# A change to a kernel

A Trainium2 kernel in raw Bass. Each change is traced through the code before it is run; then its result is given, and at the end why.

## The inputs

The reference program's inputs, by name, type and shape:

~~~text
x: float32 [8, 1024, 512]
cond_1024: float32 [8, 512]
L0_cond_Wqkv: float32 [512, 1536]
L0_cond_bqkv: float32 [1536]
L0_cond_Wproj: float32 [512, 512]
L0_cond_bproj: float32 [512]
L0_cond_W1: float32 [512, 2048]
L0_cond_b1: float32 [2048]
L0_cond_W2: float32 [2048, 512]
L0_cond_b2: float32 [512]
L0_cond_Wt: float32 [512, 3072]
L0_cond_bt: float32 [3072]
L0_cond_g1: float32 [512]
L0_cond_be1: float32 [512]
L0_cond_g2: float32 [512]
L0_cond_be2: float32 [512]
L1_cond_w_proj: float32 [1024, 512]
L1_cond_b_proj: float32 [1024]
L1_cond_rms_weight: float32 [512]
~~~

## The kernel

This version passes the check below. Parts that the changes do not touch are left out, as marked.

~~~python
import collections
import numpy as np
from contextlib import ExitStack
import concourse.bass as bass
from concourse import mybir
def build_block(nc, t, out):
    fp32 = mybir.dt.float32
    fp32r = mybir.dt.float32r
    ALU = mybir.AluOpType
    ACT = mybir.ActivationFunctionType
    AX = mybir.AxisListType
    B, L, D = t["x"].shape
    P = 128
    H, HD = 16, 32
    MLP = t["W1"].shape[1]
    KD = D // P
    KM = MLP // P
    CH = 512
    NCH = L // CH
    TT = CH // P
    NG = H * HD // P
    GH = P // HD
    KT = L // P
    LN_EPS, RMS_EPS, Q_EPS = 1e-5, 1e-6, 1e-5
    SCALE = float(HD) ** -0.5
    ROUND = 12582912.0
    NC = B * NCH
    RAW = 3 * D // 2
    WR = t["w_projT"].shape[1] // P
    BT, GAMMA, BETA, BQK, B1 = 0, (24, 32), (28, 36), 40, 48
    GATE1, GATE1_BIAS, GATE2, GATE2_BIAS, RMS_SCALE, RMS_SHIFT = range(6)
    PARTS = 3 * HD
    ROWS = PARTS + 2
    NU = B * NG * NCH
    NGRP = B * NG
    PER_B = NG * NCH
    N_MAX = GH * TT * NCH
    ORDER = ("ssgmmmssmsmawVVsslmmsmmsVmsmsmsmsmsmsVV!ssmsmsm"
             "smmsmsmtsrpmsVDVVjsjnsmmjjmsjjmjjsmmjsmssmjsmjj")
    POOL_ORDER = "-6-3A-7B51"
    LAST = KT - 1
    LEAD = N_MAX - ORDER.split("!")[0].count("m")
    PV_LAG = 2
    ROTATING = 4
    PAIRS = {"A": (0, 1), "B": (2, 3)}
    PROJ_LAG = PER_B + 1
    EARLY = N_MAX + 1 + LEAD
    LAST_ORDER = ("sss" + "J" * 12 + "sVVee" + "sJsJsJsJVdD" + "sJsJsJsJVd" * 6 + "J" * 8 + "Vd")
    LEFT = list(range(NU - 1 - PROJ_LAG, B * KT))
    HB = 2
    NPC = KM // HB
    TR, SIDE, MM = (0, 1), 2, (3, 4, 5, 6, 7)
    SMAX, ST, PV_BANK, SPARE = (0, 1, 2), (3, 4, 5), 6, 7
    ACC, TR2, UP = (0, 1, 2, 3), (4, 5), (6, 7)
    whole = ExitStack()
    with whole:
        def sem(name):
            return whole.enter_context(nc.semaphore(name))
        def sems(name, n):
            return [sem(f"{name}{i}") for i in range(n)]
        ALIGN, COARSE = 32, 512
        holes = [[-(-nc.sbuf_base // ALIGN) * ALIGN, nc.sbuf_top // ALIGN * ALIGN]]
        class Region:
            def __init__(self, top=False):
                self.spans, self.top = [], top
            def __call__(self, name, shape, dt=fp32, coarse=False):
                size = -(-int(np.prod(shape[1:])) * 4 // ALIGN) * ALIGN
                step = COARSE if coarse or dt is fp32r and size >= 2048 else ALIGN
                if self.top:
                    fits = [(x, (x[1] - size) // step * step) for x in reversed(holes)]
                else:
                    fits = [(x, -(-x[0] // step) * step) for x in holes]
                fits = [(x, at) for x, at in fits if x[0] <= at and at + size <= x[1]]
                assert fits, f"no room for {name}: {size} bytes, holes {holes}"
                hole, at = fits[0]
                if self.top:
                    self.spans.append((at, hole[1]))
                    hole[1] = at
                else:
                    self.spans.append((hole[0], at + size))
                    hole[0] = at + size
                return nc.alloc_sbuf_tensor_at(name, shape, dt, offset=at)
            def close(self):
                cuts = sorted([list(x) for x in self.spans] + [x for x in holes if x[0] < x[1]])
                holes[:] = []
                for lo, hi in cuts:
                    if holes and holes[-1][1] == lo:
                        holes[-1][1] = hi
                    else:
                        holes.append([lo, hi])
        keep = Region()
        ident = keep("ident", [P, P], coarse=True)
        ones = keep("ones", [P, HD])
        cols = keep("cols", [P, 64])
        ln_scale = keep("ln_scale", [P, 2, KD, B])
        ln_shift = keep("ln_shift", [P, 2, KD, B])
        stats2 = keep("stats2", [P, TT, 6])
        moments2 = keep("moments2", [P, TT, 2])
        inv_std2 = keep("inv_std2", [P, TT])
        gelu_probe = keep("gelu_probe", [P, 1])
        exp_probe = keep("exp_probe", [P, 1])
        s1 = Region()
        x_in = s1("x_in", [P, TT, D])
        xT_bufs = [s1(f"xT_in{i}", [P, KD, CH], coarse=True) for i in range(2)]
        xn = xT_bufs[0]
        wqkv_hi = s1("wqkv_hi", [P, KD, 3 * D], fp32r)
        wqkv_lo = s1("wqkv_lo", [P, KD, 3 * D], fp32r)
        h_full = [s1(f"h_full{i}", [P, CH]) for i in range(2)]
        spread = s1("spread", [P, 2 * CH])
        packed = s1("packed", [P, 2, TT])
        hT = [(s1(f"hT_hi{i}", [P, KD, CH], fp32r), s1(f"hT_lo{i}", [P, KD, CH], fp32r))
              for i in range(2)]
        qk_out = [s1(f"qk_out{i}", [P, 2, CH], fp32r) for i in range(3)]
        v_out = [s1(f"v_out{i}", [P, D]) for i in range(3)]
        bv = s1("bv", [P, D])
        stats = s1("stats", [P, TT, 6])
        moments = s1("moments", [P, TT, 2])
        inv_std = s1("inv_std", [P, TT])
        s0 = Region()
        wt = [s0(f"wt{i}", [P, KD, 3 * D]) for i in range(2)]
        wqkv_raw = [s0(f"wqkv_raw{i}", [P, RAW]) for i in range(KD)]
        condT = s0("condT", [P, KD, B])
        siluT = s0("siluT", [P, KD, HD])
        ln_rows = s0("ln_rows", [P, 2, D])
        fold = s0("fold", [P, B])
        row_bias = s0("row_bias", [B, 2, D])
        rows = s0("rows", [B, 2, D])
        ln_cols = s0("ln_cols", [P, 2, 2, KD])
        s0.close()
        sq = Region()
        wp = sq("wp", [P, KD, WR * P])
        wq_tmp = [sq(f"wq_tmp{i}", [P, D]) for i in range(2)]
        cq = sq("cq", [B, D])
        cq_tmp = sq("cq_tmp", [B, D])
        cqT = sq("cqT", [P, KD, HD])
        small = sq("small", [P, 16])
        ones_sq = sq("ones_sq", [P, P])
        out_bias = sq("out_bias", [B, 3, D])
        emb = sq("emb", [B, 2, D])
        sq.close()
        early = Region(top=True)
        wproj_region = Region(top=True)
        k_stack = [early("k_stack0", [ROWS, GH, L], fp32r)]
        q_stack = [None, early("q_stack1", [ROWS, GH, CH], fp32r)]
        v_group = [early("v_group0", [P, KT, P], coarse=True)]
        q_stack[0] = early("q_stack0", [ROWS, GH, CH], fp32r)
        max_part = early("max_part", [P, N_MAX])
        max_q = early("max_q", [P, GH * TT])
        negmax_hi = early("negmax_hi", [GH * TT, P], fp32r)
        negmax_lo = early("negmax_lo", [GH * TT, P], fp32r)
        probs_own = [early("probs0", [P, GH, CH], coarse=True)]
        wproj_hi = wproj_region("wproj_hi", [P, KD, D], fp32r)
        wproj_lo = wproj_region("wproj_lo", [P, KD, D], fp32r)
        s1.close()
        s2 = Region()
        project_region = Region(top=True)
        k_stack.append(s2("k_stack1", [ROWS, GH, L], fp32r))
        q_stack.append(s2("q_stack2", [ROWS, GH, CH], fp32r))
        probs_own += [s2(f"probs{kt}", [P, GH, CH], coarse=True) for kt in range(1, KT - ROTATING)]
        probs_round = [s2(f"probs_round{i}", [P, GH, CH], coarse=True) for i in range(ROTATING)]
        v_group.append(s2("v_group1", [P, KT, P], coarse=True))
        attn = [s2("attn_other", [P, NG, L]), project_region("attn_last", [P, NG, L])]
        attn_hi = [project_region(f"attn_hi{i}", [P, NG, P], fp32r) for i in range(2)]
        attn_lo = [project_region(f"attn_lo{i}", [P, NG, P], fp32r) for i in range(2)]
        gated = [project_region(f"gated{i}", [P, D]) for i in range(2)]
        gates = [s2("gates_other", [P, D]), project_region("gates_last", [P, D])]
        den_turned = project_region("den_turned", [P, CH])
        den_inv = project_region("den_inv", [P, CH // HD])
        weighted = [project_region(f"weighted{i}", [P, CH]) for i in range(2)]
        last = Region(top=True)
        gate1_bias = last("gate1_bias", [P, D])
        s2.close()
        early.close()
        s3 = Region()
        w_raw_region = Region(top=True)
        w_raw = [w_raw_region(f"w_raw{i}", [P, HB * D]) for i in range(3)]
        x1 = [last("x1_0", [P, TT, D])]
        xn_mlp = last("xn2", [P, TT, D], coarse=True)
        w1_hi, w1_lo, w2_hi, w2_lo = [], [], [], []
        def piece_buffers(count):
            for n in range(len(w1_hi), len(w1_hi) + count):
                w1_hi.append(s3(f"w1_hi{n}", [P, KD, HB * P], fp32r))
                w1_lo.append(s3(f"w1_lo{n}", [P, KD, HB * P], fp32r))
                w2_hi.append(s3(f"w2_hi{n}", [P, HB, D], fp32r))
                w2_lo.append(s3(f"w2_lo{n}", [P, HB, D], fp32r))
        piece_buffers(NPC // 2)
        h_hi = s3("h2_hi", [P, KD, CH], fp32r)
        h_lo = s3("h2_lo", [P, KD, CH], fp32r)
        g_full = [s3(f"g_full{i}", [P, CH]) for i in range(2)]
        work = [s3(f"work{i}", [P, CH]) for i in range(2)]
        g_parts = [s3(f"g_parts{i}", [P, 2, CH], fp32r) for i in range(3)]
        rows3 = s3("rows3", [P, 4, D])
        square_sum = s3("square_sum", [P, TT])
        wproj_region.close()
        project_region.close()
        piece_buffers(NPC - NPC // 2)
        w_raw_region.close()
        x1.append(s3("x1_1", [P, TT, D]))
        y_out = [s3(f"y_out{i}", [P, D]) for i in range(2)]
        rms_eps = s3("rms_eps", [P, 1])
        rms_root = s3("rms_root", [P, TT + 1])
        psum = whole.enter_context(nc.psum_tensor("psum", [P, 8, 512], fp32))
        qk_dram = nc.dram_tensor("qk_parts", (B, 2, 2 * D, L), fp32, kind="Internal").ap()
        v_dram = nc.dram_tensor("v_rows", (B, L, D), fp32, kind="Internal").ap()
        gated_dram = nc.dram_tensor("gated_attention", (B, L, D), fp32, kind="Internal").ap()
        stat_dram = nc.dram_tensor("token_stats", (NC, 2 * CH), fp32, kind="Internal").ap()
        rows_dram = nc.dram_tensor("cond_rows", (6, B, D), fp32, kind="Internal").ap()
        pool_const, pool_wsplit, pool_ones = sem("pool_const"), sem("pool_wsplit"), sem("pool_ones")
        pool_pad, dve_fold, pe_rows, act_rows = (sem("pool_pad"), sem("dve_fold"), sem("pe_rows"),
                                                 sem("act_rows"))
# ... lines 211 to 231 left out
        pe_st, act_exp, pe_pv, act_weighted = (sem("pe_st"), sem("act_exp"), sem("pe_pv"),
                                               sem("act_weighted"))
        pe_merged = sem("pe_merged")
        pool_sum, pe_den, dve_turned, dve_recip, dve_spread, dve_attn = (
            sem("pool_sum"), sem("pe_den"), sem("dve_turned"), sem("dve_recip"),
            sem("dve_spread"), sem("dve_attn"))
# ... lines 238 to 242 left out
        a_pair = {"A": sem("a_pair01"), "B": sem("a_pair23")}
# ... lines 244 to 260 left out
        def bank1(n):
            return MM[(n + 3) % 5]
        def side_step(c, j):
            return None if c == 0 or j in (1, 2) else (c - 1) * 6 + {0: 0}.get(j, j - 2)
        def feature_at(c, j):
            if c == NC - 1:
                return None
            return ({1: 0, 3: 1, 5: 2, 6: 3} if c else {3: 0, 4: 1, 6: 2, 7: 3}).get(j)
        def side_load(step):
            return {10: 2, 11: 3, 13: 5, 14: 6, 15: 7, 16: 8, 58: 43}.get(step)
        def side_part(step):
            if step is None or step < 10:
                return None
            return step - 8 if step < 13 else step - 14 if step >= 19 else None
        def piece_of(n):
            return (n + 1) * P > RAW
        def wp_piece(r):
            k, part = divmod(r, WR // KD)
            return wp[:, k, part * D:(part + 1) * D]
        def probs(u, kt):
            if kt < KT - ROTATING:
                return probs_own[kt]
            return probs_round[(u + kt) % ROTATING]
        POOL_STEPS = [(what, POOL_ORDER[i - 1:i] == "-") for i, what in enumerate(POOL_ORDER)
                      if what != "-"]
        SUMS = ([int(w) for w, before in POOL_STEPS if w.isdigit() and not before]
                + [int(w) for w, before in POOL_STEPS if w.isdigit() and before])
        MERGED = [to for _, to in PAIRS.values()]
        LAST_SUMS = [kt for kt in SUMS if kt not in MERGED]
        def sums_done(u, kt):
            return len(SUMS) * u + (LAST_SUMS if u == NU - 2 else SUMS).index(kt) + 1
        def sp_stage1(sp):
            sp.dma_start(condT[:, :, :], t["condT"]).then_inc(a_cond, 16)
# ... lines 294 to 313 left out
            def load_wt_part(k):
                sp.dma_start(wt[1][:, k, :], wt_view[:, k, 3 * D:6 * D]).then_inc(a_wt[1], 16)
# ... lines 316 to 367 left out
        def load_xT_part(sp, c, k):
            b, half = divmod(c, NCH)
            sp.dma_start(xT_bufs[c % 2][:, k, :],
                         t["xT"][b, k * P:(k + 1) * P, half * CH:(half + 1) * CH]
                         ).then_inc(a_xT[c % 2], 16)
        def load_x_part(sp, c, i):
            b, half = divmod(c, NCH)
            sp.dma_start(x_in[:, i, :], t["x"][b, half * CH:(half + 1) * CH, :]
                         .rearrange("(p t) d -> p t d", t=TT)[:, i, :]).then_inc(a_x, 16)
        def store_stats(sp, c):
            sp.wait_ge(dve_mean, c)
            sp.wait_ge(act_sqrt1, c + 1)
            sp.dma_start(stat_dram[c].rearrange("(v p t) -> p v t", v=2, t=TT),
                         packed[:, :, :]).then_inc(a_stat, 16)
        def load_stats(sp, c):
            sp.wait_ge(a_stat, 16 * c)
            if c >= 2:
                sp.wait_ge(dve_full, c * KD)
            sp.dma_start(spread[:, :], stat_dram[c].partition_broadcast(P)).then_inc(a_spread, 16)
        def x_chunk(c):
            b, half = divmod(c, NCH)
            return t["x"][b, half * CH:(half + 1) * CH, :].rearrange("(t p) d -> p t d", p=P)
# ... lines 390 to 418 left out
        def load_wp_part(sp, k):
            sp.dma_start(wp[:, k, :], t["w_projT"][k * P:(k + 1) * P, :]).then_inc(a_wp, 16)
# ... lines 421 to 437 left out
        def load_keys(sp, G, parts=(0, 1, 2)):
            b, g = divmod(G, NG)
            at = D + g * P
            for n in parts:
                part = n % 2
                sp.dma_start(
                    k_stack[G % 2][n * HD:(n + 1) * HD, :, :].bitcast(fp32),
                    qk_dram[b, part, at:at + P, :].rearrange("(h d) t -> d h t", h=GH)
                ).then_inc(a_k[G % 2], 16)
        def load_values(sp, G):
            b, g = divmod(G, NG)
            sp.dma_start(v_group[G % 2][:, :, :],
                         v_dram[b, :, g * P:(g + 1) * P].rearrange("(k p) f -> p k f", p=P)
                         ).then_inc(a_vg[G % 2], 16)
        def load_q(sp, u):
            G, h = divmod(u, NCH)
            b, g = divmod(G, NG)
            for n, part in enumerate((0, 0, 1)):
                sp.dma_start(
                    q_stack[u % 3][n * HD:(n + 1) * HD, :, :].bitcast(fp32),
                    qk_dram[b, part, g * P:(g + 1) * P, h * CH:(h + 1) * CH]
                    .rearrange("(h d) t -> d h t", h=GH)).then_inc(a_q[u % 3], 16)
        def send_max(sp, u):
            sp.wait_ge(dve_neghi, u + 1)
            sp.wait_ge(dve_smax, ring_of_send(u) + 1)
            if u >= 3:
                sp.wait_ge(pe_st, (u - 2) * 32)
            for n, m in enumerate((negmax_hi, negmax_lo)):
                sp.dma_start(q_stack[u % 3][PARTS + n:PARTS + n + 1, :, :].bitcast(fp32),
                             m[:, :].bitcast(fp32)).then_inc(a_m[u % 3], 16)
        def ring_of_send(u):
            if u == 0:
                return N_MAX
            return N_MAX * (u + 1) + u
        def three_pass(pe, dst, terms, between=None):
            last = None
            for n, (lh, ll, rh, rl) in enumerate(terms):
                if between:
                    between()
                pe.matmul(dst, lh, rh, start=n == 0, stop=False)
                pe.matmul(dst, lh, rl, start=False, stop=False)
                last = pe.matmul(dst, ll, rh, start=False, stop=n == len(terms) - 1)
            return last
# ... lines 481 to 496 left out
        def pe_norm_vectors(pe, half):
            pe.wait_ge(dve_fold, 1)
            for n in range(2):
                pe.wait_ge(act_rows, 2 * half + (n + 1 if half == 0 else 2))
                for f in range(KD):
                    j = n * KD + f
                    i = pe.matmul(psum[:, SIDE, j * B:(j + 1) * B],
                                  ln_rows[:, n, f * P:(f + 1) * P], fold[:, :], start=True,
                                  stop=True)
            i.then_inc(pe_side, 1)
        def pe_features(pe, f):
            if f == 0:
                pe.wait_ge(dve_xn, 1)
            if f >= 2:
                pe.wait_ge(dve_full, f - 1)
            for i in range(TT):
                tr = pe.transpose(psum[:, TR[f % 2], i * P:(i + 1) * P],
                                  xn[:, i, f * P:(f + 1) * P], ident[:, :])
            tr.then_inc(pe_feat, 1)
# ... lines 516 to 551 left out
            def __init__(self):
                self.n, self.turn = 0, 0
        def bank_plan():
# ... lines 555 to 560 left out
            for u in range(NU - 1):
                tile = u - PROJ_LAG
                for what in ORDER:
                    if what == "!" or what == "m" and maxima < NU * N_MAX:
                        turns.append(free.popleft())
# ... lines 566 to 580 left out
        TURNS, DENS, PRODUCTS, COPIES = bank_plan()
        TAIL_DEN = PRODUCTS[LEFT[0] - 1][0]
        LAST_DEN, *LEFT_BANKS = [bank for bank in (*SMAX, SPARE) if bank != TAIL_DEN]
        LEFT_BANKS.append(TAIL_DEN)
        def pe_maximum(pe, at):
# ... lines 586 to 589 left out
            G = u // NCH
# ... lines 591 to 602 left out
        def pe_send_max(pe, at, u):
            bank, freed, count = TURNS[at.turn]
            pe.wait_ge(freed, count)
            pe.wait_ge(dve_gather, u + 1)
            pe.transpose(psum[0:GH * TT, bank, 0:P], max_q[:, :],
                         ident[:, :]).then_inc(pe_smax, 1)
            at.turn += 1
# ... lines 610 to 616 left out
            def early():
                if at.n < N_MAX + LEAD:
                    pe_maximum(pe, at)
# ... lines 620 to 711 left out
        def act_sqrt(act, c):
            act.wait_ge(dve_norm1, 4 * (c + 1))
            if c > 1:
                act.wait_ge(a_stat, 16 * (c - 1))
            act.activation(packed[:, 1, :] if c else inv_std[:, :], inv_std[:, :],
                           ACT.Sqrt).then_inc(act_sqrt1, 1)
        def act_norm_rows(act, half, n):
            act.wait_ge(pe_rows, 2 * half + n + 1)
            if half:
                act.wait_ge(pe_side, 1)
            act.activation(ln_rows[:, n, :], psum[:, SIDE if half else MM[2 + n], :],
                           ACT.Copy).then_inc(act_rows, 1)
        def act_split_wqkv(act, n, k):
            act.wait_ge(a_wraw[k], 16 * (n + 1))
            act.activation(wqkv_hi[:, k, n * RAW:(n + 1) * RAW], wqkv_raw[k][:, :],
                           ACT.Copy).then_inc(act_wsplit, 1)
        def act_feature(act, c, f):
            n = c * KD + f
            if n == 0:
                act.wait_ge(side_free, 1)
            act.wait_ge(dve_full, n + 1)
            if c >= 2 and f == 0:
                act.wait_ge(pe_proj1, (c - 1) * 12)
            act.activation(hT[c % 2][0][:, f, :], h_full[n % 2][:, :], ACT.Identity,
                           bias=ln_shift[:, 0, f, c // NCH:c // NCH + 1]).then_inc(act_feat, 1)
# ... lines 737 to 759 left out
        def dve_normalise(dve):
            dve.wait_ge(act_sqrt1, 1)
            for i in range(TT):
                s = dve.tensor_scalar(xn[:, i, :], x_in[:, i, :], moments[:, i, 0:1],
                                      inv_std[:, i:i + 1], ALU.subtract, ALU.mult)
            s.then_inc(dve_xn, 1)
        def dve_norm_columns(dve, half):
            bt_at = BT + half * 3 * KD
            shift, scale = cols[:, bt_at:bt_at + KD], cols[:, bt_at + KD:bt_at + 2 * KD]
            gamma, beta = (cols[:, at:at + KD] for at in (GAMMA[half], BETA[half]))
            first, second = ln_cols[:, half, 0, :], ln_cols[:, half, 1, :]
            dve.wait_ge(a_vec, 16)
            dve.scalar_tensor_tensor(first, scale, 1.0, gamma, ALU.add, ALU.mult)
            dve.scalar_tensor_tensor(second, scale, 1.0, beta, ALU.add,
                                     ALU.mult).then_inc(dve_lncols, 1)
            dve.wait_ge(dve_lncols, 2 * half + 1)
            dve.tensor_tensor(second, second, shift, ALU.add).then_inc(dve_lncols, 1)
        def dve_norm_vectors(dve, half):
            def wide(x):
                return x.unsqueeze(2).to_broadcast([P, KD, B])
            def part(n):
                return (psum[:, SIDE, n * KD * B:(n + 1) * KD * B]
                        .rearrange("p (k b) -> p k b", k=KD))
# ... lines 783 to 820 left out
        def dve_feature_lo(dve, c, f):
            n = c * KD + f
            if c >= 2 and f == 0:
                dve.wait_ge(pe_proj1, (c - 1) * 12)
            dve.wait_ge(act_feat, n + 1)
            b = c // NCH
            dve.scalar_tensor_tensor(hT[c % 2][1][:, f, :], h_full[n % 2][:, :],
                                     ln_shift[:, 0, f, b:b + 1],
                                     hT[c % 2][0][:, f, :].bitcast(fp32), ALU.add,
                                     ALU.subtract).then_inc(dve_lo, 1)
        def dve_fold_rows(dve, out, bias, n, bank=SIDE):
            for k in range(KD):
                if k:
                    dve.wait_ge(dve_part, n * (KD - 1) + k)
                i = dve.tensor_tensor(out, psum[k * HD:k * HD + B, bank, :], out if k else bias,
                                      ALU.add)
                i.then_inc(dve_part if k < KD - 1 else side_free, 1)
# ... lines 838 to 955 left out
        def dve_send_max(dve, at, u):
            dve.wait_ge(pe_smax, at.turn + 1)
            if u:
                dve.wait_ge(a_m[(u - 1) % 3], 32 * ((u - 1) // 3 + 1))
            bank = TURNS[at.turn][0]
            dve.tensor_scalar(negmax_hi[:, :], psum[0:GH * TT, bank, 0:P], -1.0, None,
                              ALU.mult).then_inc(dve_neghi, 1)
            dve.wait_ge(dve_neghi, u + 1)
            dve.scalar_tensor_tensor(negmax_lo[:, :], psum[0:GH * TT, bank, 0:P], -1.0,
                                     negmax_hi[:, :].bitcast(fp32), ALU.mult,
                                     ALU.subtract).then_inc(dve_smax, 1)
            at.turn += 1
# ... lines 968 to 982 left out
            def early(count):
                for _ in range(count):
                    if at.n < N_MAX + LEAD:
                        dve_maximum(dve, at)
# ... lines 987 to 1050 left out
        def sp_attention(sp):
# ... lines 1052 to 1056 left out
            for u in range(NU - 1):
# ... lines 1058 to 1071 left out
                values = 0
                for what in ORDER:
                    if what == "!":
                        send_max(sp, u + 1)
# ... lines 1076 to 1085 left out
        def load_gates(sp, b):
            sp.dma_start(gates[b % 2][:, :],
                         rows_dram[GATE1, b].partition_broadcast(P)).then_inc(a_g[b % 2], 16)
        def store_gated(sp, n):
            b, i = divmod(n, KT)
            sp.wait_ge(dve_gated, n + 1)
            sp.dma_start(gated_dram[b, i * P:(i + 1) * P, :],
                         gated[n % 2][:, :]).then_inc(a_gated[n % 2], 16)
        def pe_score(pe, u, kt, h):
            G = u // NCH
            n = (u * KT + kt) * GH + h
            if kt == 0 and h == 0:
                pe.wait_ge(a_m[u % 3], 32 * (u // 3 + 1))
                pe.wait_ge(pool_ones, min(G, 1) + 1)
            if n >= 3:
                pe.wait_ge(act_exp, n - 2)
            else:
                pe.wait_ge(dve_evict1, NC * 12 - 4 + n)
            pe.matmul(psum[:, ST[n % 3], :], k_stack[G % 2][0:ROWS, h, kt * P:(kt + 1) * P],
                      q_stack[u % 3][0:ROWS, h, :], start=True, stop=True).then_inc(pe_st, 1)
        def pe_values(pe, u, kt):
            G = u // NCH
# ... lines 1108 to 1119 left out
        def pe_denominators(pe, u):
            if u == NU - 2:
                bank = TAIL_DEN
            else:
                bank, freed, count = DENS[u]
                pe.wait_ge(freed, count)
            pe.wait_ge(pool_sum, sums_done(u, (LAST_SUMS if u == NU - 2 else SUMS)[-1]))
            for h in range(GH):
                i = pe.matmul(psum[h * HD:(h + 1) * HD, bank, :], ones[:, :],
                              probs(u, KT - ROTATING)[:, h, :], start=u < NU - 2, stop=True)
            i.then_inc(pe_den, 1)
# ... lines 1131 to 1146 left out
        def pe_project(pe, n, bank):
            for m in range(3 * KD):
                pe_project_product(pe, n, bank, m)
        def pe_attention(pe, at):
            for u in range(NU - 1):
                scores, values, products = 0, 0, 0
                for what in ORDER:
                    if what == "s":
                        pe_score(pe, u, *divmod(scores, GH))
# ... lines 1156 to 1161 left out
                        if values >= PV_LAG:
                            pe_values(pe, u, values - PV_LAG)
                        elif u:
                            pe_values(pe, u - 1, values - PV_LAG + KT)
                        values += 1
                    elif what == "D" and u:
                        pe_denominators(pe, u - 1)
                    elif what == "j" and u - PROJ_LAG >= 0:
                        bank, freed, count = PRODUCTS[u - PROJ_LAG]
                        if products == 0:
                            pe.wait_ge(freed, count)
                        pe_project_product(pe, u - PROJ_LAG, bank, products)
                        products += 1
        def act_project(act, n):
            b, i = divmod(n, KT)
            if b < B - 1:
                act.wait_ge(dve_attn, PER_B * (b + 1))
            else:
                act.wait_ge(dve_attn, NU - 1 if i < KT // 2 else NU)
            if n >= 2:
                act.wait_ge(pe_proj2, n - 1)
            act.activation(attn_hi[n % 2][:, :, :], attn[b % 2][:, :, i * P:(i + 1) * P],
                           ACT.Copy).then_inc(act_ahi, 1)
        def act_copy_high(act, n):
            bank, freed, count = COPIES[n]
            act.wait_ge(freed, count)
            act.wait_ge(act_ahi, n + 1)
            act.activation(psum[:, bank, :], attn_hi[n % 2][:, :, :].bitcast(fp32)
                           .rearrange("p g t -> p (g t)"), ACT.Copy).then_inc(act_hicopy, 1)
        def act_weigh(act, u):
            act.wait_ge(pe_pv, KT * (u + 1))
            if u >= 2:
                act.wait_ge(dve_attn, u - 1)
            act.activation(weighted[u % 2][:, :], psum[:, PV_BANK, :],
                           ACT.Copy).then_inc(act_weighted, 1)
        def act_wait_for_stage1(act, kt):
            if kt == 0:
                act.wait_ge(pool_wprojlo, 1)
            elif kt == 1:
                act.wait_ge(pe_proj1, NC * 12)
            elif kt == 4:
                act.wait_ge(dve_evict1, NC * 12)
                for i in range(3):
                    act.wait_ge(a_qk[i], 16 * ((NC * 8 + 2 - i) // 3))
                    act.wait_ge(a_v[i], 16 * ((NC * 4 + 2 - i) // 3))
        def act_wait_for_buffer(act, u, kt):
            if kt >= KT - ROTATING:
                before = KT - ROTATING + (kt + 1) % ROTATING
                act.wait_ge(pe_pv, KT * (u - 1) + before + 1)
                if before == KT - ROTATING:
                    act.wait_ge(pe_den, u)
                else:
                    act.wait_ge(pool_sum, sums_done(u - 1, before))
            else:
                act.wait_ge(pe_pv, KT * (u - 1) + kt + 1)
                if kt % 2 and u == NU - 1:
                    act.wait_ge(pe_merged, MERGED.index(kt) + 1)
                elif kt % 2:
                    act.wait_ge(pool_sum, sums_done(u - 1, kt))
                else:
                    act.wait_ge(a_pair["AB"[kt // 2]], 16 * u)
        def act_exponential(act, u, kt, h):
            if h == 0 and u == 0:
                act_wait_for_stage1(act, kt)
            elif h == 0:
                act_wait_for_buffer(act, u, kt)
            n = (u * KT + kt) * GH + h
            act.wait_ge(pe_st, n + 1)
            act.activation(probs(u, kt)[:, h, :], psum[:, ST[n % 3], :],
                           ACT.Exp, scale=SCALE).then_inc(act_exp, 1)
        def act_attention(act):
            for u in range(NU - 1):
                tile = u - PROJ_LAG
                scores = 0
                for what in ORDER:
                    if what == "s":
                        act_exponential(act, u, *divmod(scores, GH))
                        scores += 1
                    elif what == "w" and u:
                        act_weigh(act, u - 1)
                    elif what == "a" and tile >= 0:
                        act_project(act, tile)
                        act_copy_high(act, tile)
                        if u == NU - 2:
                            act_project(act, LEFT[0])
        def den_bank(u):
            return LAST_DEN if u == NU - 1 else TAIL_DEN if u == NU - 2 else DENS[u][0]
        def dve_turn(dve, u):
            if u == 0:
                dve.wait_ge(pe_proj1, NC * 12)
                dve.wait_ge(dve_evict1, NC * 12)
                for i in range(3):
                    dve.wait_ge(a_qk[i], 16 * ((NC * 8 + 2 - i) // 3))
                    dve.wait_ge(a_v[i], 16 * ((NC * 4 + 2 - i) // 3))
            dve.wait_ge(pe_den, u + 1)
            if u:
                dve.wait_ge(dve_recip, u)
            dve.transpose(den_turned[:, :], psum[:, den_bank(u), :]).then_inc(dve_turned, 1)
        def dve_recip_columns(dve, u):
            dve.wait_ge(dve_turned, u + 1)
            if u:
                dve.wait_ge(dve_spread, u)
            dve.reciprocal(den_inv[:, :], den_turned[:, :].rearrange("p (n q) -> p n q", q=HD)
                           [:, :, 0]).then_inc(dve_recip, 1)
        def dve_spread_columns(dve, u):
            dve.wait_ge(dve_recip, u + 1)
            dve.transpose(psum[:, den_bank(u), :].rearrange("p (n q) -> p n q", q=HD),
                          den_inv[:, :].unsqueeze(2).to_broadcast([P, CH // HD, HD])
                          ).then_inc(dve_spread, 1)
        def dve_normalise_attention(dve, u):
            G, half = divmod(u, NCH)
            b, g = divmod(G, NG)
            dve.wait_ge(dve_spread, u + 1)
            dve.wait_ge(act_weighted, u + 1)
            if u % PER_B == 0 and b >= 2:
                dve.wait_ge(act_ahi, 8 * (b - 1))
                dve.wait_ge(dve_alo, 8 * (b - 1))
            dve.tensor_tensor(attn[b % 2][:, g, half * CH:(half + 1) * CH], weighted[u % 2][:, :],
                              psum[:, den_bank(u), :], ALU.mult).then_inc(dve_attn, 1)
        def dve_gate(dve, n, bank):
            b = n // KT
            dve.wait_ge(pe_proj2, n + 1)
            if n % KT == 0:
                dve.wait_ge(a_g[b % 2], 16 * (b // 2 + 1))
            if n >= 2:
                dve.wait_ge(a_gated[n % 2], 16 * (n // 2))
            dve.tensor_tensor(gated[n % 2][:, :], psum[:, bank, :], gates[b % 2][:, :],
                              ALU.mult).then_inc(dve_gated, 1)
        def dve_project(dve, n):
            b, i = divmod(n, KT)
            dve.wait_ge(act_hicopy, n + 1)
            if n >= 2:
                dve.wait_ge(pe_proj2, n - 1)
            dve.tensor_tensor(attn_lo[n % 2][:, :, :], attn[b % 2][:, :, i * P:(i + 1) * P],
                              psum[:, COPIES[n][0], :].rearrange("p (g t) -> p g t", g=NG),
                              ALU.subtract).then_inc(dve_alo, 1)
        def dve_attention(dve, at):
            for u in range(NU - 1):
                for what in ORDER:
                    if what == "m":
                        dve_maximum(dve, at)
                    elif what == "!":
                        dve_send_max(dve, at, u + 1)
                    elif what == "g" and u - PROJ_LAG >= 1:
                        dve_gate(dve, u - PROJ_LAG - 1, PRODUCTS[u - PROJ_LAG - 1][0])
                    elif what == "t" and u:
                        dve_turn(dve, u - 1)
                    elif what == "r" and u:
                        dve_recip_columns(dve, u - 1)
                    elif what == "p" and u:
                        dve_spread_columns(dve, u - 1)
                    elif what == "n" and u:
                        dve_normalise_attention(dve, u - 1)
                    elif what == "l" and u - PROJ_LAG >= 0:
                        dve_project(dve, u - PROJ_LAG)
        def pool_project(pool, n):
            b, i = divmod(n, KT)
            pool.wait_ge(act_ahi, n + 1)
            pool.wait_ge(pe_proj2, n - 1)
            pool.tensor_tensor(attn_lo[n % 2][:, :, :], attn[b % 2][:, :, i * P:(i + 1) * P],
                               attn_hi[n % 2][:, :, :].bitcast(fp32),
                               ALU.subtract).then_inc(pool_alo, 1)
        def pool_pair(pool, u, which):
            of, to = PAIRS[which]
            pool.wait_ge(act_exp, (u * KT + to + 1) * GH)
            pool.wait_ge(pe_pv, KT * u + to + 1)
            pool.dma_start(out=probs(u, to)[:, :, :], in_=probs(u, of)[:, :, :],
                           accum_op=ALU.add).then_inc(a_pair[which], 16)
        def pool_add(pool, u, kt):
            total = probs(u, KT - ROTATING)
            first = kt == SUMS[0]
            if first:
                pool.wait_ge(act_exp, (u * KT + KT - ROTATING + 1) * GH)
                pool.wait_ge(pe_pv, KT * u + KT - ROTATING + 1)
            else:
                pool.wait_ge(pool_sum, sums_done(u, kt) - 1)
            if kt < KT - ROTATING:
                pool.wait_ge(a_pair["AB"[kt // 2]], 16 * (u + 1))
            else:
                pool.wait_ge(act_exp, (u * KT + kt + 1) * GH)
            pool.tensor_tensor(total[:, :, :], total[:, :, :], probs(u, kt)[:, :, :],
                               ALU.add).then_inc(pool_sum, 1)
        def pool_attention(pool):
            pool.wait_ge(dve_centred, (NC - 1) * KD)
            pool.wait_ge(dve_norm1, 4 * NC)
            pool.wait_ge(pool_wprojlo, 1)
            pool.memset(k_stack[1][PARTS:ROWS, :, :].bitcast(fp32), 1.0).then_inc(pool_ones, 1)
            pool.wait_ge(pe_proj1, NC * 12)
            pool.wait_ge(dve_evict1, NC * 12)
            for i in range(3):
                pool.wait_ge(a_qk[i], 16 * ((NC * 8 + 2 - i) // 3))
                pool.wait_ge(a_v[i], 16 * ((NC * 4 + 2 - i) // 3))
            pool.wait_ge(pool_ones, 2)
            for u in range(NU - 1):
                for what, before in POOL_STEPS:
                    v = u - before
                    if v < 0:
                        continue
                    if what in PAIRS:
                        pool_pair(pool, v, what)
                    elif v < NU - 2 or int(what) not in MERGED:
                        pool_add(pool, v, int(what))
            pool_project(pool, LEFT[0])
        ALL_MAXIMA = ring_of_send(NU - 1) + 1
        def left_bank(n):
            return LEFT_BANKS[(n - LEFT[0]) % 3]
        def weight_view(m):
            n, which = divmod(m, 2)
            raw = w_raw[m % 3]
            at = n * HB
            if which == 0:
                return (raw[:, :].rearrange("p (a b) -> p a b", a=KD),
                        t["W1"].rearrange("(k p) m -> p k m", p=P)[:, :, at * P:(at + HB) * P],
                        w1_hi[n], w1_lo[n])
            return (raw[:, :].rearrange("p (a b) -> p a b", a=HB),
                    t["W2"].rearrange("(k p) m -> p k m", p=P)[:, at:at + HB, :],
                    w2_hi[n], w2_lo[n])
        def load_weights(sp, m):
            view, src, _, _ = weight_view(m)
            if m >= 3:
                sp.wait_ge(act_w12, m - 2)
                sp.wait_ge(pool_w12, m - 2)
            sp.dma_start(view, src).then_inc(a_wr[m % 3], 16)
        def act_weights(act, m):
            view, _, hi, _ = weight_view(m)
            act.wait_ge(a_wr[m % 3], 16 * (m // 3 + 1))
            act.activation(hi[:, :, :], view, ACT.Copy).then_inc(act_w12, 1)
        def pool_weights(pool, m):
            view, _, hi, lo = weight_view(m)
            pool.wait_ge(a_wr[m % 3], 16 * (m // 3 + 1))
            pool.wait_ge(act_w12, m + 1)
            pool.tensor_tensor(lo[:, :, :], view, hi[:, :, :].bitcast(fp32),
                               ALU.subtract).then_inc(pool_w12, 1)
        def load_x1(sp, c):
            b, half = divmod(c, NCH)
            sp.dma_start(x1[c % 2][:, :, :],
                         t["x"][b, half * CH:(half + 1) * CH, :]
                         .rearrange("(t p) d -> p t d", p=P)).then_inc(a_x1[c % 2], 16)
        def load_gated(sp, c):
            b, half = divmod(c, NCH)
            sp.dma_start(xn_mlp[:, :, :],
                         gated_dram[b, half * CH:(half + 1) * CH, :]
                         .rearrange("(t p) d -> p t d", p=P)).then_inc(a_gr, 16)
        def load_gate1_bias(sp, b):
            sp.dma_start(gate1_bias[:, :],
                         rows_dram[GATE1_BIAS, b].partition_broadcast(P)).then_inc(a_g1b, 16)
        def load_rows3(sp, b):
            for n in range(4):
                sp.dma_start(rows3[:, n, :],
                             rows_dram[GATE2 + n, b].partition_broadcast(P)).then_inc(a_r3, 16)
        TAIL_SPLITS = 6
        def load_first_chunk(sp):
            sp.wait_ge(pe_pv, KT * (NU - 2))
            sp.wait_ge(pe_st, 32 * (NU - 2))
            sp.wait_ge(pe_smax, ring_of_send(NU - 3) + 1)
            for i in range(2):
                sp.wait_ge(a_gated[i], 16 * (TT // 2))
            load_x1(sp, 0)
            load_gated(sp, 0)
            load_gate1_bias(sp, 0)
            for m in range(3):
                load_weights(sp, m)
        def sp_tail(sp):
            for tile in range(LEFT[0] - 1, LEFT[4]):
                store_gated(sp, tile)
            sp.wait_ge(pe_den, NU)
            sp.wait_ge(act_weighted, NU)
            sp.wait_ge(pe_proj2, LEFT[4])
            load_rows3(sp, 0)
            loaded = 3
            for n, tile in enumerate(LEFT[4:], 4):
                store_gated(sp, tile)
                if n in (4, 5, 7, 9):
                    load_weights(sp, loaded)
                    loaded += 1
            return TAIL_SPLITS, loaded
        def pe_merged_denominators(pe, n):
            u = NU - 2
            if n == 0:
                pe.wait_ge(dve_gated, LEFT[0])
            pe.wait_ge(a_pair["AB"[n]], 16 * (u + 1))
            for h in range(GH):
                i = pe.matmul(psum[h * HD:(h + 1) * HD, TAIL_DEN, :], ones[:, :],
                              probs(u, MERGED[n])[:, h, :], start=n == 0, stop=False)
            i.then_inc(pe_merged, 1)
        def pe_last_denominators(pe, kt):
            if kt == 0:
                pe.wait_ge(dve_smax, ALL_MAXIMA)
                pe.wait_ge(dve_attn, NU - 2)
            pe.wait_ge(act_exp, ((NU - 1) * KT + kt + 1) * GH)
            for h in range(GH):
                i = pe.matmul(psum[h * HD:(h + 1) * HD, den_bank(NU - 1), :], ones[:, :],
                              probs(NU - 1, kt)[:, h, :], start=kt == 0, stop=kt == LAST)
            if kt == LAST:
                i.then_inc(pe_den, 1)
        def pe_tail(pe):
            u = NU - 1
            scores, values, merged, dens, products = 0, 0, 0, 0, 0
            for what in LAST_ORDER:
                if what == "s":
                    pe_score(pe, u, *divmod(scores, GH))
                    scores += 1
                elif what == "V":
                    if values >= PV_LAG:
                        pe_values(pe, u, values - PV_LAG)
                    else:
                        pe_values(pe, u - 1, values - PV_LAG + KT)
                    values += 1
                elif what == "e":
                    pe_merged_denominators(pe, merged)
                    merged += 1
                elif what == "D":
                    pe_denominators(pe, u - 1)
                elif what == "d":
                    pe_last_denominators(pe, dens)
                    dens += 1
                elif what == "J":
                    n, m = divmod(products, 3 * KD)
                    if m == 0:
                        pe_wait_left_bank(pe, n)
                    pe_project_product(pe, LEFT[n], left_bank(LEFT[n]), m)
                    products += 1
            for n, tile in enumerate(LEFT[4:], 4):
                pe_wait_left_bank(pe, n)
                pe_project(pe, tile, left_bank(tile))
                if n in (5, 7):
                    pe_transpose_h(pe, 0, (n - 5, n - 4))
        def pe_wait_left_bank(pe, n):
            if n < 2:
                pe.wait_ge(dve_smax, ALL_MAXIMA)
                pe.wait_ge(dve_attn, NU - 2)
            elif n == 2:
                pe.wait_ge(dve_attn, NU - 1)
            else:
                pe.wait_ge(dve_gated, LEFT[n - 3] + 1)
        def act_tail(act):
            u = NU - 1
            scores, values = 0, 0
            for what in LAST_ORDER:
                if what == "s":
                    act_exponential(act, u, *divmod(scores, GH))
# ... lines 1503 to 1529 left out
            def normalise(v):
                dve_turn(dve, v)
                dve_recip_columns(dve, v)
                dve_spread_columns(dve, v)
                dve_normalise_attention(dve, v)
            def gate(n):
                dve_gate(dve, LEFT[n], left_bank(LEFT[n]))
# ... lines 1537 to 1553 left out
        def pool_residual(pool, c):
            for k in range(4):
                pool_residual_part(pool, c, k)
# ... lines 1557 to 1626 left out
        def store_y(sp, c, n):
            b, half = divmod(c, NCH)
            at = half * CH + n * P
            k = c * TT + n
            sp.wait_ge(pool_out, k + 1)
            sp.dma_start(out[b, at:at + P, :], y_out[k % 2][:, :]).then_inc(a_y[k % 2], 16)
# ... lines 1633 to 1678 left out
        def pe_down_products(pe, n, m):
            i = n % KM
            piece, at = divmod(i, HB)
            gp = g_parts[n % 3]
            cut = slice(m * P, (m + 1) * P)
            pe.matmul(psum[:, ACC[m], :], gp[:, 0, cut], w2_hi[piece][:, at, :],
                      start=i == 0, stop=False)
            pe.matmul(psum[:, ACC[m], :], gp[:, 0, cut], w2_lo[piece][:, at, :],
                      start=False, stop=False)
            return pe.matmul(psum[:, ACC[m], :], gp[:, 1, cut], w2_hi[piece][:, at, :],
                             start=False, stop=i == KM - 1)
# ... lines 1690 to 1704 left out
        def pe_mlp(pe):
            for c in range(NC):
                for n in range(2):
                    if c:
                        pe_transpose_h(pe, c, (2 * n, 2 * n + 1))
                        pe_down_tile(pe, c - 1, KM - 2 + n)
                for i in range(KM):
                    pe_up_tile(pe, c, i)
                    if i >= 2 and c * KM + i < NC * KM - 1:
                        pe_down_tile(pe, c, i - 2)
            pe_down_end(pe)
        def act_sqrt_mlp(act, c):
            act.wait_ge(dve_norm2, 4 * (c + 1))
            act.activation(inv_std2[:, :], inv_std2[:, :], ACT.Sqrt).then_inc(act_sqrt2, 1)
        def act_transpose_h(act, c, blocks):
            for f in blocks:
                n = c * KD + f
                act.wait_ge(dve_full2, n + 1)
                if f == 0 and c:
                    act.wait_ge(pe_up, c * KM)
                act.activation(h_hi[:, f, :], work[f % 2][:, :], ACT.Copy).then_inc(act_h2, 1)
        def act_up_tile(act, c, i):
            n = c * KM + i
            bias = cols[:, B1 + i:B1 + i + 1]
            act.wait_ge(pe_up, n + 1)
            if n >= 2:
                act.wait_ge(dve_glo, n - 1)
            act.activation(g_full[n % 2][:, :], psum[:, UP[n % 2], :], ACT.Gelu,
                           bias=bias).then_inc(act_g, 1)
            if n >= 3:
                act.wait_ge(pe_down, (n - 2) * TT)
            act.activation(g_parts[n % 3][:, 0, :], psum[:, UP[n % 2], :], ACT.Gelu,
                           bias=bias).then_inc(act_ghi, 1)
        def act_finish(act, c):
            for n in range(TT):
                act.wait_ge(dve_x2, c * TT + TT)
                if n == 0 and c:
                    act.wait_ge(dve_out, c * TT)
                if n >= 2:
                    act.wait_ge(act_sq, c * TT + n - 1)
                act.activation(work[n % 2][:, :], x1[c % 2][:, n, :], ACT.Square,
                               accum_out=square_sum[:, n:n + 1]).then_inc(act_sq, 1)
            act.wait_ge(dve_rms, 2 * (c + 1))
            act.activation(square_sum[:, :], square_sum[:, :], ACT.Sqrt).then_inc(act_rms, 1)
# ... lines 1749 to 1801 left out
        def dve_rows_mlp(dve, c):
            x_tile = x1[c % 2]
            dve.wait_ge(act_sqrt2, c + 1)
            if c:
                dve.wait_ge(pe_tr2, c * KD)
            for i in range(TT):
                s = dve.tensor_scalar(xn_mlp[:, i, :], x_tile[:, i, :], moments2[:, i, 0:1],
                                      inv_std2[:, i:i + 1], ALU.subtract, ALU.mult)
            s.then_inc(dve_xn2, 1)
# ... lines 1811 to 1832 left out
        def dve_up_tile(dve, c, i):
            n = c * KM + i
            dve.wait_ge(act_ghi, n + 1)
            if n >= 3:
                dve.wait_ge(pe_down, (n - 2) * TT)
            dve.tensor_tensor(g_parts[n % 3][:, 1, :], g_full[n % 2][:, :],
                              g_parts[n % 3][:, 0, :].bitcast(fp32),
                              ALU.subtract).then_inc(dve_glo, 1)
# ... lines 1841 to 1855 left out
        def dve_finish_second(dve, c):
            dve.wait_ge(act_sq, (c + 1) * TT)
            dve.tensor_scalar(square_sum[:, :], square_sum[:, :], 1.0 / D, RMS_EPS, ALU.mult,
                              ALU.add).then_inc(dve_rms, 1)
            dve.wait_ge(dve_rms, 2 * c + 1)
            dve.reciprocal(square_sum[:, :], square_sum[:, :]).then_inc(dve_rms, 1)
        def dve_finish_third(dve, c, n):
            k = c * TT + n
            if n == 0:
                dve.wait_ge(act_rms, c + 1)
            if k >= 2:
                dve.wait_ge(a_y[k % 2], 16 * (k // 2))
            elif k == 0:
                dve.wait_ge(pool_w12, 2 * NPC)
            dve.scalar_tensor_tensor(y_out[k % 2][:, :], x1[c % 2][:, n, :],
                                     square_sum[:, n:n + 1], rows3[:, 2, :], ALU.mult,
                                     ALU.mult).then_inc(dve_out, 1)
# ... lines 1873 to 1885 left out
        def dve_end_scale(dve, n):
            if n == 0:
                dve.wait_ge(pe_tr2, NC * KD)
            dve.wait_ge(act_end_root, n + 1)
            dve.reciprocal(square_sum[:, n:n + 1], rms_root[:, n:n + 1]).then_inc(dve_end_inv, 1)
            dve.wait_ge(dve_end_inv, n + 1)
            dve.scalar_tensor_tensor(xn_mlp[:, n, :], x1[(NC - 1) % 2][:, n, :],
                                     square_sum[:, n:n + 1], rows3[:, 2, :], ALU.mult,
                                     ALU.mult).then_inc(dve_end_out, 1)
        def dve_end(dve):
            for n in range(TT):
                dve_end_residual(dve, n)
                if n >= 2:
                    dve_end_scale(dve, n - 2)
            for n in range(TT - 2, TT):
                dve_end_scale(dve, n)
# ... lines 1902 to 1920 left out
        def pool_finish_third(pool, c, n):
            k = c * TT + n
            pool.wait_ge(dve_out, k + 1)
            y = y_out[k % 2]
            pool.tensor_tensor(y[:, :], y[:, :], rows3[:, 3, :], ALU.add).then_inc(pool_out, 1)
# ... lines 1926 to 1957 left out
        def _(sp):
            sp_stage1(sp)
            sp_attention(sp)
            done, loaded = sp_tail(sp)
            sp_mlp(sp, done, loaded)
            for k in range(2):
                sp.wait_ge(a_y[k], 16 * ((NC - 1) * TT // 2))
            for n in range(TT):
                sp.wait_ge(a_end[n], 16)
        @block.scalar
        def _(act):
            act_stage1(act)
            act_attention(act)
            act_mlp(act, act_tail(act))
        @block.vector
        def _(dve):
            at = Place()
            dve_stage1(dve, at)
            dve_attention(dve, at)
            dve_tail(dve)
            dve_mlp(dve)
        @block.gpsimd
        def _(pool):
            pool_stage1(pool)
            pool_attention(pool)
            pool_mlp(pool, pool_tail(pool))
        @block.tensor
        def _(pe):
            at = Place()
            pe_stage1(pe, at)
            pe_attention(pe, at)
            pe_tail(pe)
            pe_mlp(pe)
_SHORT = {"cond_1024": "cond"}
def kernel(**inputs):
# ... lines 1993 to 2005 left out
    for short, a in laid.items():
        a = np.ascontiguousarray(a)
        arrays[f"in_{short}"] = a
        tensors[short] = nc.dram_tensor(f"in_{short}", a.shape, mybir.dt.from_np(a.dtype),
                                        kind="ExternalInput").ap()
    x = arrays["in_x"]
    out = nc.dram_tensor("out_0", x.shape, mybir.dt.from_np(x.dtype), kind="ExternalOutput").ap()
# ... lines 2013 to 2016 left out
~~~

## The check

Each version is built for the chip and then run in the instruction-level simulator with its race detector on. The run must end, and the outputs must be finite and agree with the reference within bounds. A version can fail by a data race, a semaphore race, a deadlock, NaN or inf, wrong values, a read of memory that it has not written, or a refusal by the build. The simulator fills memory that was never written with NaN and refuses most reads of bytes that still belong to an earlier tile. The race detector takes semaphore waits and drains, with what follows from them, as order. Queue order serves between TensorE's matmuls and transposes, except in the row-tile case below; on another engine it does not order a compute instruction's write after an earlier compute instruction's read, whatever the distance. It also counts as data races, when nothing orders them, two engines on one PSUM bank and 32-partition quadrant, reads included; two matmuls from different row tiles of one tiling mode into one bank and quadrant; and two Pool instructions in which different Q7 cores both read or both write the same 16 partitions, the cores being counted from each operand's start partition. A wait on an engine's compute instruction covers its earlier compute instructions. Most reads of SBUF or PSUM bytes last written under another tensor's name are refused, padding included.

## Change 1, to the kernel above

~~~diff
--- before.py
+++ after.py
@@ -35,9 +35,9 @@
     NGRP = B * NG
     PER_B = NG * NCH
     N_MAX = GH * TT * NCH
-    ORDER = ("ssgmmmssmsmawVVsslmmsmmsVmsmsmsmsmsmsVV!ssmsmsm"
-             "smmsmsmtsrpmsVDVVjsjnsmmjjmsjjmjjsmmjsmssmjsmjj")
-    POOL_ORDER = "-6-3A-7B51"
+    ORDER = ("gsmssmmsmwVVmsmmsmssmmalVVs!smsjmssmmsjmsmjssmj"
+             "smsmsjsmmsmsjsmsmjsmjmVVDtVrVpnsmsjmmjsmssmjsmj")
+    POOL_ORDER = "-3A-6-7B15"
     LAST = KT - 1
     LEAD = N_MAX - ORDER.split("!")[0].count("m")
     PV_LAG = 2
@@ -1329,7 +1329,7 @@
                            accum_op=ALU.add).then_inc(a_pair[which], 16)
         def pool_add(pool, u, kt):
             total = probs(u, KT - ROTATING)
-            first = kt == SUMS[0]
+            first = kt == (LAST_SUMS if u == NU - 2 else SUMS)[0]
             if first:
                 pool.wait_ge(act_exp, (u * KT + KT - ROTATING + 1) * GH)
                 pool.wait_ge(pe_pv, KT * u + KT - ROTATING + 1)
~~~

### Trace

1. Hunks in order.
 - `ORDER`: issue order in `sp_attention`, `pe_attention`, `act_attention`, `dve_attention` and `bank_plan`, hence banks 0, 1, 2, 7 and `TURNS`, `DENS`, `PRODUCTS`, `COPIES`. `LEAD` and `EARLY` derive from it.
 - `POOL_ORDER`: `POOL_STEPS`, `SUMS`, `LAST_SUMS`, `sums_done`, so every `pool_sum` threshold.
 - `pool_add`: `first` follows `LAST_SUMS` for u = NU-2.

2. Letter counts. The indices in `PAIRS` and `POOL_ORDER` fit KT = 8, NCH = 2, N_MAX = 32. The new string has s 17+15 = 32, m 17+15 = 32, V 4+4, j 4+8 = 12, and one each of g, w, a, l, !, D, t, r, p, n. Total 94, as before. Every score, maximum and product is still issued.

3. `LEAD`. Ten m precede "!", against 15 before, so `LEAD` goes from 17 to 22. At "!" of u, maxima done are 32+22+32u+10 = 32(u+2), exactly all of unit u+1. `ring_of_send(u+1)` = 32(u+2)+u+1 agrees. In iteration NU-2 the 22 m after "!" exceed NU*32 and are skipped. Stage 1 must issue 54 early maxima instead of 49; `early` stops at `N_MAX + LEAD` on both engines, but the number of call sites is left out.

4. `SUMS`. The steps become 3 before, A, 6 before, 7 before, B, 1, 5. `SUMS` = [1,5,3,6,7]; `LAST_SUMS` = [5,6,7]. Pool's sequence in iteration u is 3(u-1), A(u), 6(u-1), 7(u-1), B(u), 1(u), 5(u), so increments follow `SUMS`. Kt 7 stays last.

5. Is the total ready for its new first addend? 1(u) waits `act_exp` (8u+5)*4, `pe_pv` 8u+5 and `a_pair["A"]` 16(u+1): ACT's write, PE's read and the accumulating DMA are covered. 5(u) waits `sums_done`-1 = 5u+1 and its exponentials. For u = NU-2, 1 is skipped; the changed `first` makes 5 take the `act_exp` and `pe_pv` waits instead of a previous sum. That closes the race the old expression would have left against PE's read.

6. Buffer reuse. `act_wait_for_buffer` for kt=1 asks 5(u-1)+1, kt=3 asks +3, kt=4 asks +2 (old probs 5), kt=5 asks +4, kt=6 asks +5, kt=7 asks `pe_den` u. Each is the count after the named addition. Even kt below 4 take `a_pair` 16u. The rotating slot (u+kt)%4 agrees with old kt+1.

7. Can Pool and PE wait in a ring? A(u) needs eight exponentials and `pe_pv` 8u+2. V numbers 0,1 are pv(u-1,6..7); numbers 2,3 are pv(u,0..1). The fourth V stands after exactly eight s, giving kt 0 and 1. D stands after six V and needs 7(u-1), behind A(u): satisfied earlier on PE. V numbers 4 to 7 need at most 24 scores; 26 are issued by D.

8. Does D block on ACT? Before D scores reach index 25, kt 6. That exponential asks `pool_sum` of 7(u-1), not D. Kt 7, which needs `pe_den` u, starts after D. No cycle.

9. DVE and ACT order. `w` follows four s and precedes VV: ACT waits for `pe_pv` 8u, and PE's VV need only finished exponentials of u-1. `a` then `l` adjoin; `act_project` needs attention from iteration 8b+8, finished before tile u-9. The j all follow l. `t` now follows D, then r, p, n, each with its semaphore wait. `g` opens the iteration, after all 12 j of the preceding tile.

10. Banks. The product bank lives from the first j to the next g, the denominator bank from D to n; at most two of four are held beside a maximum. `a` comes after g, so a copy bank adds no third. Most release lines of `bank_plan` are left out; the visible part walks `ORDER` itself.

11. Last iteration. u = NU-2 issues 3(NU-3), A, 6 and 7 of NU-3, B, 5, then `pool_project`. `pool_tail` is left out. `pe_merged_denominators` takes merged kt 1, 3 from the pair semaphores, and `LAST_SUMS` is unchanged.

12. SP. Four V instead of five precede "!". The V-triggered loads are left out; `send_max` itself waits only on earlier DVE and PE work, and no printed cycle appears.

13. Weighing. Nothing printed fails. The riskiest new access is 1(u) adding into `probs(u, 4)`, closed by the waits under `if first:`. The residual risk is a deadlock from the 22-maxima lead or SP's hidden V loads. The forecast is a pass.

Verdict before the run: it passes the check (chance of passing: 75 in 100).

### Result

The version passed the check. It also gave the right result on a Trainium2 chip.

## Why change 1 passed

A near version failed with a data race:

~~~text
RaceCondition: Single-core race (core 0)
WRITE(probs_round2_123) without proper synchronization with prior op READ(probs_round2_123) which is PE instruction #9388, but this WRITE is only synchronized with PE instructions through #9383.
Prior Instruction I-36404 :  PE Matmult wait:S[act_exp]>=2004 out=[dt.float32@psum_set+3072:[[4096, 32], [1, 512]]] in=[dt.float32@probs_round2_123_set:[[2048, 128], [1, 512]], dt.float32@v_group1_125_set+512:[[1024, 128], [1, 32]]] start_tensor_calc=False stop_tensor_calc=False tile_size=(128, 32) tile_position=(0, 0) 
[cut]
~~~

From that version to this one:

~~~diff
--- before.py
+++ after.py
@@ -1330,5 +1330,5 @@
         def pool_add(pool, u, kt):
             total = probs(u, KT - ROTATING)
-            first = kt == SUMS[0]
+            first = kt == (LAST_SUMS if u == NU - 2 else SUMS)[0]
             if first:
                 pool.wait_ge(act_exp, (u * KT + KT - ROTATING + 1) * GH)
~~~

The place most easily broken is the first addition into `probs(u, 4)` for u = NU-2. The new `POOL_ORDER` gives `SUMS` = [1, 5, 3, 6, 7], but kt 1 is skipped there because it is in `MERGED`, so kt 5 comes first. With `first = kt == (LAST_SUMS if u == NU - 2 else SUMS)[0]`, kt 5 takes the branch that waits `pe_pv` for `KT * u + KT - ROTATING + 1`.

The near version compared with `SUMS[0]` = 1, so no addition of that unit entered the branch. Its message fits exactly: `act_exp>=2004` is (62·8 + 4 + 1)·4, hence unit 62, kt 4. Its output offset 3072 is bank 6, `PV_BANK`. `probs_round[(62 + 4) % 4]` is `probs_round2`.

Pool's last wait on PE was pair B's `pe_pv` 500, which covers kt 3; the missing value is 501. In the else branch kt 5 waited only `pool_sum` 310 and `act_exp` 2008, neither of which follows PE's read. The writer is cut from the message, but the one line that differs changes the waits of that addition alone.

The rule, from the check's stated terms and the message, is that a write needs a wait covering the other engine's earlier read. The old `POOL_ORDER` put 5 first in both lists, which protected the unchanged expression.

The trace in hindsight. Step 5 decided it: it found that kt 1 is skipped at u = NU-2 and that the changed `first` gives kt 5 the `pe_pv` wait, and it named the race the old expression would leave, which the near run then showed. Step 6 lists the counts for ordinary units only; for u = NU-1 kt 4, 5 and 6 ask +1, +2 and +3 by `LAST_SUMS`, which also holds. Steps 3, 10, 11 and 12 rested partly on left-out lines: the early maxima sites, the bank releases, `pool_tail` and the SP loads. The pass settles the doubt in step 13 about deadlock from the lead of 22 or SP's hidden loads, in the simulator; the stated chip run also gave the right result.

To carry over. When a reordering changes which element of a list comes first, check each special unit that skips elements: the addition that actually runs first there must still take the waits that protect the accumulator's bytes.
